# GpSimd synchronisation around the constant-row memsets of the key ring, inside a hand-scheduled attention, layer-norm and int8 linear kernel

A Trainium2 kernel in raw Bass, reviewed for correctness before it was run.

## The reference

~~~python
import numpy as np
import jax
import jax.numpy as jnp
def _softmax(x, axis=-1):
    return jax.nn.softmax(x, axis=axis)
def _gelu(x):
    return jax.nn.gelu(x, approximate=True)
def _silu(x):
    return jax.nn.silu(x)
def _sigmoid(x):
    return jax.nn.sigmoid(x)
def _layernorm(x, axis=-1, eps=1e-05):
    m = jnp.mean(x, axis=axis, keepdims=True)
    v = jnp.var(x, axis=axis, keepdims=True)
    return (x - m) / jnp.sqrt(v + eps)
def _scatter_add(tgt, idx, src, axis=0):
    return tgt.at[idx].add(src)
def _segment_sum(src, seg, n):
    return jax.ops.segment_sum(src, seg, n)
kernel_name = 'mk_seq_postln_d1_jaxref_r8_5f2a38'
def setup_inputs(seed: int=0):
    np.random.seed(seed)
    _w = jnp.asarray
    def _L0_attn_setup():
        import jax, jax.numpy as jnp
        import numpy as np
        import math
        B, L, D, H = (32, 64, 512, 32)
        HD = D // H
        key = jax.random.key(seed)
        ks = jax.random.split(key, 9)
        s = 1.0 / math.sqrt(D)
        return {'x': jax.random.normal(ks[0], (B, L, D), jnp.float32), 'Wq': jax.random.normal(ks[1], (D, D), jnp.float32) * s, 'bq': jax.random.normal(ks[2], (D,), jnp.float32) * s, 'Wk': jax.random.normal(ks[3], (D, D), jnp.float32) * s, 'bk': jax.random.normal(ks[4], (D,), jnp.float32) * s, 'Wv': jax.random.normal(ks[5], (D, D), jnp.float32) * s, 'bv': jax.random.normal(ks[6], (D,), jnp.float32) * s, 'Wo': jax.random.normal(ks[7], (D, D), jnp.float32) * s, 'bo': jax.random.normal(ks[8], (D,), jnp.float32) * s}
    _L0_attn_in = _L0_attn_setup()
    def _L0_ffn_setup():
        import jax, jax.numpy as jnp
        from jax import lax
        import numpy as np
        QMAX = 127.0
        key = jax.random.key(seed)
        k1, k2, k3, k4 = jax.random.split(key, 4)
        B, S, D_in, D_out = (4, 256, 512, 512)
        x = jax.random.normal(k1, (B, S, D_in), dtype=jnp.float32)
        weight_q = jax.random.randint(k2, (D_out, D_in), -127, 128, dtype=jnp.int32).astype(jnp.int8)
        weight_scale = (jax.random.uniform(k3, (D_out,), dtype=jnp.float32) + 0.5) * 0.01
        bias = jax.random.normal(k4, (D_out,), dtype=jnp.float32) * 0.02
        return {'x': x, 'weight_q': weight_q, 'weight_scale': weight_scale, 'bias': bias}
    _L0_ffn_in = _L0_ffn_setup()
    _d = {'L0_attn_x': _L0_attn_in['x'], 'L0_attn_Wq': _L0_attn_in['Wq'], 'L0_attn_bq': _L0_attn_in['bq'], 'L0_attn_Wk': _L0_attn_in['Wk'], 'L0_attn_bk': _L0_attn_in['bk'], 'L0_attn_Wv': _L0_attn_in['Wv'], 'L0_attn_bv': _L0_attn_in['bv'], 'L0_attn_Wo': _L0_attn_in['Wo'], 'L0_attn_bo': _L0_attn_in['bo'], 'L0_ffn_weight_q': _L0_ffn_in['weight_q'], 'L0_ffn_weight_scale': _L0_ffn_in['weight_scale'], 'L0_ffn_bias': _L0_ffn_in['bias']}
    _x0 = _d['L0_attn_x']
    _d['L0_attn_x'] = jax.random.normal(jax.random.fold_in(jax.random.key(seed), 1), (2, 512, 512), dtype=_x0.dtype)
    del _x0
    return _d
def reference(L0_attn_x, L0_attn_Wq, L0_attn_bq, L0_attn_Wk, L0_attn_bk, L0_attn_Wv, L0_attn_bv, L0_attn_Wo, L0_attn_bo, L0_ffn_weight_q, L0_ffn_weight_scale, L0_ffn_bias):
    def _L0_attn_ref(x, Wq, bq, Wk, bk, Wv, bv, Wo, bo):
        import jax, jax.numpy as jnp
        import numpy as np
        import math
        B, L, D, H = (32, 64, 512, 32)
        HD = D // H
        b, l, d = x.shape
        h, hd = (H, HD)
        q = (x @ Wq.T + bq).reshape(b, l, h, hd).transpose(0, 2, 1, 3)
        k = (x @ Wk.T + bk).reshape(b, l, h, hd).transpose(0, 2, 1, 3)
        v = (x @ Wv.T + bv).reshape(b, l, h, hd).transpose(0, 2, 1, 3)
        scores = jnp.einsum('bhqd,bhkd->bhqk', q, k) / math.sqrt(hd)
        causal = jnp.tril(jnp.ones((l, l), bool))
        scores = jnp.where(causal, scores, -jnp.inf)
        att = jax.nn.softmax(scores, axis=-1)
        out = jnp.einsum('bhqk,bhkd->bhqd', att, v)
        out = out.transpose(0, 2, 1, 3).reshape(b, l, d)
        return out @ Wo.T + bo
    def _L0_ffn_ref(x, weight_q, weight_scale, bias):
        import jax, jax.numpy as jnp
        from jax import lax
        import numpy as np
        QMAX = 127.0
        orig_shape = x.shape
        x2 = x.reshape(-1, orig_shape[-1])
        amax = jnp.max(jnp.abs(x2), axis=-1, keepdims=True)
        x_scale = jnp.maximum(amax, 1e-08) / QMAX
        x_q = jnp.clip(jnp.round(x2 / x_scale), -128.0, QMAX).astype(jnp.int8)
        acc = lax.dot_general(x_q, weight_q, (((1,), (1,)), ((), ())), preferred_element_type=jnp.int32)
        out = acc.astype(jnp.float32) * x_scale * weight_scale[None, :]
        out = out.reshape(*orig_shape[:-1], out.shape[-1]) + bias
        return out
    x = L0_attn_x
    x = _layernorm(x + _L0_attn_ref(x, L0_attn_Wq, L0_attn_bq, L0_attn_Wk, L0_attn_bk, L0_attn_Wv, L0_attn_bv, L0_attn_Wo, L0_attn_bo), axis=-1)
    x = _layernorm(x + _L0_ffn_ref(x, L0_ffn_weight_q, L0_ffn_weight_scale, L0_ffn_bias), axis=-1)
    return x
_drawn_inputs = setup_inputs
def setup_inputs(seed=0):
    import zlib
    import numpy as np
    out = dict(_drawn_inputs(seed))
    spreads = {}
    factors = {'L0_attn_bq': 6.112, 'L0_attn_bk': 64.0, 'L0_ffn_bias': 52.166}
    for name, (base, spread) in spreads.items():
        noise = np.random.default_rng([zlib.crc32(name.encode()), seed]).standard_normal(out[name].shape)
        drawn = base * np.exp(spread * noise) if base else spread * noise
        out[name] = jnp.asarray(drawn.astype(out[name].dtype))
    for name, factor in factors.items():
        out[name] = (out[name] * factor).astype(out[name].dtype)
    return out
~~~

## The kernel before

This version failed with a data race:

~~~text
RaceCondition: Serialization hazard (Pool instruction with Q7 core 6 writing SBUF partitions 96-111 then Pool instruction with Q7 core 0 writing SBUF partitions 96-111): the earlier instruction is Pool instruction #57 and engine Pool is only synchronized with Pool instructions through #8 when the current instruction issues; two Q7 cores both reading, or both writing, the same 16 SBUF partitions at the same time can corrupt data and hang the Pool engine (seen on trn2 hardware). Make the Pool engine wait for the earlier instruction's completion before it issues the current one.
Earlier instruction:
I-3533 :  PL TensorCopy wait:S[part_mid]>=16 out=[dt.bfloat16@slots_k_50_set+22016:[[24576, 128], [1, 512]]] in=[dt.bfloat16@slots_k_50_set+19968:[[24576, 128], [1, 512]]]  update:S[copies_done]++1
Current instruction:
I-3535 :  PL Memset wait:S[proj_done]>=16 out=[dt.bfloat16@kr0_73_set+196608:[[2048, 3], [1, 2048]]] mode=Const constant=16256  update:S[pool_step]++1
~~~

~~~python
from contextlib import ExitStack
import concourse.bass as bass
from concourse import mybir
F32 = mybir.dt.float32
F32R = mybir.dt.float32r
BF16 = mybir.dt.bfloat16
I8 = mybir.dt.int8
ALU = mybir.AluOpType
ACT = mybir.ActivationFunctionType
AX = mybir.AxisListType
P = 128
B, L, D = 2, 512, 512
H, HD = 32, 16
KC = D // P
T = B * L
GH = 2
NG = H // GH
S4 = GH * B
GM = P // (GH * HD)
NB = 6
RB = NB * HD
RM = 3
UNITS = 6
BIG = -3.0e38
MAGIC = 1.5 * 2.0 ** 23
KB = 1024
Q_HI, Q_MID, Q_LO = (3, 4, 5), (1, 2), (0,)
K_HI, K_MID, K_LO = (0, 2, 4), (1, 3), (5,)
def unit(u):
    return [(3, 0, 2, 512), (3, 2, 2, 512), (2, 0, 2, 384), (2, 2, 2, 384), (1, 0, 4, 256), (0, 0, 4, 128)][u]
def build(nc, xT, x, WqT, bq, WkT, bk, WvT, bv, WoT, bo, WfT, ws, fb, out):
    with ExitStack() as ctx:
        def at(name, shape, dt, offset):
            return nc.alloc_sbuf_tensor_at(name, shape, dt, offset=base + offset)
        def sem(name):
            return ctx.enter_context(nc.semaphore(name))
        base = -(-nc.sbuf_base // 32) * 32
        ctx.enter_context(nc.sbuf_tensor("arena", [P, 206 * 256], F32))
        slots_q = at("slots_q", [P, KC, NB, T], BF16, 0)
        slots_k = at("slots_k", [P, KC, NB, T], BF16, 48 * KB)
        v_all = at("v_all", [P, B * KC, D], F32, 96 * KB)
        w_hi, w_lo, x_hi, x_lo = [], [], [], []
        for w in range(2):
            w_hi.append(at(f"w_hi{w}", [P, KC, D], F32R, (112 + 16 * w) * KB))
            w_lo.append(at(f"w_lo{w}", [P, KC, D], F32R, (120 + 16 * w) * KB))
        for b in range(B):
            x_hi.append(at(f"x_hi{b}", [P, KC, L], F32R, (144 + 16 * b) * KB))
            x_lo.append(at(f"x_lo{b}", [P, KC, L], F32R, (152 + 16 * b) * KB))
        raw = [at(f"raw{i}", [P, 512], F32, (176 + 2 * i) * KB) for i in range(4)]
        full = [at(f"full{i}", [P, L], F32, (184 + 2 * i) * KB) for i in range(4)]
        bv_all = at("bv_all", [P, D], F32, 202 * KB)
        ring_at = (128, 136, 112, 120)
        qr = [at(f"qr{r}", [P, GH, T], BF16, ring_at[r] * KB) for r in range(4)]
        kr = [at(f"kr{r}", [P, GH, T], BF16, (ring_at[r] + 4) * KB) for r in range(4)]
        probs = [at(f"probs{r}", [P, S4 * 1280], F32, (144 + 20 * r) * KB) for r in range(2)]
        pv_sb = at("pv_sb", [P, L], F32, 200 * KB)
        v_ring = [at(f"v_ring{r}", [P, B * KC, GH * 2 * HD], F32, (202 + 2 * r) * KB) for r in range(2)]
        outsum = at("outsum", [P, KC, 3, T], F32, 48 * KB)
        attn_r = at("attn_r", [P, KC, 3, T], F32R, 0)
        attn_f = at("attn_f", [P, KC, 3, T], F32, 0)
        wo_raw = [at(f"wo_raw{k}", [P, D], F32, (48 + 12 * (k // 2) + 8 + 2 * (k % 2)) * KB) for k in range(KC)]
        wo_hi = at("wo_hi", [P, KC, D], F32R, 184 * KB)
        wo_lo = at("wo_lo", [P, KC, D], F32R, 192 * KB)
        wf = at("wf", [P, KC, D], BF16, (72 + 8) * KB)
        wf8 = at("wf8", [P, KC, D], I8, (84 + 8) * KB)
        bo_all = at("bo_all", [P, D], F32, (84 + 10) * KB)
        xb = at("xb", [P, T // P, D], F32, 96 * KB)
        z = [at(f"z{i}", [P, D], F32, (144 + 2 * i) * KB) for i in range(2)]
        x1 = [at(f"x1{i}", [P, D], F32, (148 + 2 * i) * KB) for i in range(3)]
        qa = [at(f"qa{i}", [P, D], F32, (154 + 2 * i) * KB) for i in range(2)]
        xq = [at(f"xq{i}", [P, D], BF16, (158 + i) * KB) for i in range(2)]
        xqT = [at(f"xqT{i}", [P, KC, P], BF16, (160 + i) * KB) for i in range(2)]
        y = [at(f"y{i}", [P, D], F32, (162 + 2 * i) * KB) for i in range(2)]
        z2 = [at(f"z2{i}", [P, D], F32, (166 + 2 * i) * KB) for i in range(2)]
        res = [at(f"res{i}", [P, D], F32, (170 + 2 * i) * KB) for i in range(2)]
        sq = at("sq", [P, D], F32, 174 * KB)
        fb_all = at("fb_all", [P, D], F32, 176 * KB)
        ws_all = at("ws_all", [P, D], F32, 178 * KB)
        def sb(name, shape, dt):
            return ctx.enter_context(nc.sbuf_tensor(name, shape, dt))
        mask = sb("mask", [P, P], BF16)
        ident = sb("ident", [P, P], BF16)
        bias_q = sb("bias_q", [P, KC], F32)
        bias_qs = sb("bias_qs", [P, KC], F32)
        bias_k = sb("bias_k", [P, KC], F32)
        negmax = [sb(f"negmax{i}", [P, S4, KC], F32) for i in range(2)]
        negrest = sb("negrest", [P, S4 * KC], F32)
        negparts = [sb(f"negparts{i}", [P, RM, S4 * KC], BF16) for i in range(2)]
        negrows = sb("negrows", [RM * S4 * KC, P], BF16)
        stat = sb("stat", [P, 8, T // P], F32)
        consts = sb("consts", [P, 2], F32)
        slot = [ctx.enter_context(nc.psum_tensor(f"slot{i}", [P, 2, 512], F32)) for i in range(3)]
        pv = ctx.enter_context(nc.psum_tensor("pv", [P, 512], F32))
        mt = ctx.enter_context(nc.psum_tensor("mt", [P, 1024], BF16))
        banks = [slot[i // 2][:, i % 2, :] for i in range(6)] + [pv[:, :], mt[:, :].bitcast(F32)]
        raw_loaded = [sem(f"raw_loaded{i}") for i in range(4)]
        consts_loaded = sem("consts_loaded")
        hi_done, split_done = sem("hi_done"), sem("split_done")
        consts_done, bias_done = sem("consts_done"), sem("bias_done")
        proj_done, full_ready = sem("proj_done"), sem("full_ready")
        part_hi, part_rest, part_mid, parts_done = sem("part_hi"), sem("part_rest"), sem("part_mid"), sem("parts_done")
        copies_done, v_done = sem("copies_done"), sem("v_done")
        staged = [sem(f"staged{r}") for r in range(4)]
        rows_set = [sem(f"rows_set{r}") for r in range(4)]
        rings_ready, vring_ready, v_copied = sem("rings_ready"), sem("vring_ready"), sem("v_copied")
        s_ready, max_done, negsplit = sem("s_ready"), sem("max_done"), sem("negsplit")
        negstep = sem("negstep")
        mt_ready, mt_copied = sem("mt_ready"), sem("mt_copied")
        t_ready, exp_done, masked = sem("t_ready"), sem("exp_done"), sem("masked")
        pv_ready, pv_copied = sem("pv_ready"), sem("pv_copied")
        out_moved_all = sem("out_moved_all")
        pool_step = sem("pool_step")
        recip_done, attn_f_done, attn_hi_done, attn_done = (
            sem("recip_done"), sem("attn_f_done"), sem("attn_hi_done"), sem("attn_done"))
        wo_loaded, late_loaded, xb_loaded, scale_loaded = sem("wo_loaded"), sem("late_loaded"), sem("xb_loaded"), sem("scale_loaded")
        wo_hi_done, wo_done, wf_done, xb_done = sem("wo_hi_done"), sem("wo_done"), sem("wf_done"), sem("xb_done")
        y1_ready, z_done, mean_done, sqs_done, std_done = (
            sem("y1_ready"), sem("z_done"), sem("mean_done"), sem("sqs_done"), sem("std_done"))
        rstd_done, x1_done, amax_done, xs_done, rs_done = (
            sem("rstd_done"), sem("x1_done"), sem("amax_done"), sem("xs_done"), sem("rs_done"))
        qa_done, clip_done, xq_done, xqT_ready, xqT_done = (
            sem("qa_done"), sem("clip_done"), sem("xq_done"), sem("xqT_ready"), sem("xqT_done"))
        y2_ready, x1b_done, y_done, z2_done, mean2_done = (
            sem("y2_ready"), sem("x1b_done"), sem("y_done"), sem("z2_done"), sem("mean2_done"))
        sqs2_done, std2_done, rstd2_done, res_done = (
            sem("sqs2_done"), sem("std2_done"), sem("rstd2_done"), sem("res_done"))
        stored = [sem(f"stored{i}") for i in range(2)]
        block = ctx.enter_context(nc.Block())
        chunks = []
        for k in range(KC):
            chunks.append((WqT, k, 0, w_hi[0], w_lo[0]))
            chunks.append((xT, k, 0, x_hi[0], x_lo[0]))
        chunks += [(xT, k, L, x_hi[1], x_lo[1]) for k in range(KC)]
        chunks += [(WkT, k, 0, w_hi[1], w_lo[1]) for k in range(KC)]
        chunks += [(WvT, k, 0, w_hi[0], w_lo[0]) for k in range(KC)]
        NC = len(chunks)
        EARLY = NC - KC
        def wait_pos(eng, s, v):
            if not isinstance(v, int) or v > 0:
                eng.wait_ge(s, v)
        def rounds(eng, first, last, body):
            if LOOPS:
                with eng.Fori(first, last) as M:
                    for r in range(4):
                        body(4 * M + r, r, M)
            else:
                for M in range(first, last):
                    for r in range(4):
                        body(4 * M + r, r, M)
        @block.sync
        def _(sp):
            for c, (src, k, col, _, _) in enumerate(chunks):
                if c >= 4:
                    sp.wait_ge(split_done, c - 3)
                sp.dma_start(raw[c % 4][:, :], src[k * P:(k + 1) * P, col:col + 512]).then_inc(raw_loaded[c % 4], 16)
                if c == 1:
                    sp.dma_start(bias_q[:, :], bq).then_inc(consts_loaded, 16)
                    sp.dma_start(bias_k[:, :], bk).then_inc(consts_loaded, 16)
                    sp.dma_start(bv_all[:, :], bv.partition_broadcast(P)).then_inc(consts_loaded, 16)
            def stage(n, r, m):
                wait_pos(sp, t_ready, UNITS * (n - 3) if not isinstance(n, int) or n >= 4 else 0)
                for hh in range(GH):
                    p0 = (GH * r + hh) * HD
                    sp.dma_start(qr[r][0:RB, hh, :], slots_q[p0:p0 + HD, m, :, :]).then_inc(staged[r], 16)
                    sp.dma_start(kr[r][0:RB, hh, :], slots_k[p0:p0 + HD, m, :, :]).then_inc(staged[r], 16)
            def set_rows(n, r):
                sp.wait_ge(mt_copied, n + 1)
                sp.dma_start(qr[r][RB:RB + RM, :, :], negrows[:, :]).then_inc(rows_set[r], 16)
            def move_out(n, r, m):
                sp.wait_ge(pv_copied, n + 1)
                for hh in range(GH):
                    for b in range(B):
                        s = B * hh + b
                        p0 = (GH * r + hh) * HD
                        sp.dma_start(outsum[p0:p0 + HD, m, 0:2, b * L:(b + 1) * L],
                                     pv_sb[32 * s:32 * s + 32, :]).then_inc(out_moved_all, 16)
            sp.wait_ge(parts_done, 16)
            sp.wait_ge(copies_done, 48)
            stage(0, 0, 0)
            stage(1, 1, 0)
            sp.wait_ge(v_done, 8)
            stage(2, 2, 0)
            stage(3, 3, 0)
            for k in range(1, 4):
                set_rows(k - 1, k - 1)
            def step(k, r, M):
                move_out(k - 4, r, M - 1)
                stage(k, r, M)
                set_rows(k - 1, (r + 3) % 4)
            rounds(sp, 1, NG // 4, step)
            move_out(NG - 4, 0, KC - 1)
            set_rows(NG - 1, 3)
            for k in range(KC):
                sp.dma_start(wo_raw[k][:, :], WoT[k * P:(k + 1) * P, :]).then_inc(wo_loaded, 16)
            sp.wait_ge(staged[3], 64 * KC)
            sp.dma_start(wf8[:, :, :], WfT.rearrange("(k p) n -> p k n", p=P)).then_inc(late_loaded, 16)
            sp.dma_start(bo_all[:, :], bo.partition_broadcast(P)).then_inc(late_loaded, 16)
            sp.wait_ge(v_copied, NG)
            sp.dma_start(xb[:, :, :], x.rearrange("(t p) n -> p t n", p=P)).then_inc(xb_loaded, 16)
            move_out(NG - 3, 1, KC - 1)
            move_out(NG - 2, 2, KC - 1)
            move_out(NG - 1, 3, KC - 1)
            sp.dma_start(fb_all[:, :], fb.partition_broadcast(P)).then_inc(scale_loaded, 16)
            sp.dma_start(ws_all[:, :], ws.partition_broadcast(P)).then_inc(scale_loaded, 16)
            for t in range(T // P):
                sp.wait_ge(res_done, t + 1)
                sp.dma_start(out[t * P:(t + 1) * P, :], res[t % 2][:, :]).then_inc(stored[t % 2], 16)
            for i in range(2):
                sp.wait_ge(stored[i], 16 * (T // P // 2))
        @block.tensor
        def _(pe):
            first_chunk = {0: lambda k: 2 * k + 2, 1: lambda k: 9 + k, 2: lambda k: 13 + k, 3: lambda k: 13 + k,
                           4: lambda k: 17 + k, 5: lambda k: 17 + k}
            for blk in range(6):
                mat, b = blk // 2, blk % 2
                w = mat % 2
                for k in range(KC):
                    pe.wait_ge(split_done, first_chunk[blk](k))
                    for t in range(4):
                        dst = banks[4 * (blk % 2) + t]
                        if k == 0 and blk >= 2:
                            pe.wait_ge(full_ready, 4 * (blk - 2) + t + 1)
                        c = slice(t * P, (t + 1) * P)
                        for n, (wa, xa) in enumerate(((w_hi, x_hi), (w_lo, x_hi), (w_hi, x_lo))):
                            if mat < 2:
                                lhsT, rhs = wa[w][:, k, c], xa[b][:, k, :]
                            else:
                                lhsT, rhs = xa[b][:, k, c], wa[w][:, k, :]
                            mm = nc.tensor.matmul(dst, lhsT, rhs, start=(k == 0 and n == 0), stop=(k == KC - 1 and n == 2))
                        if k == KC - 1:
                            mm.then_inc(proj_done, 1)
            def scores(k, r, u, peeled):
                i, s0, ns, width = unit(u)
                if u == 0:
                    pe.wait_ge(staged[r], 64 * ((k // 4 if isinstance(k, int) else 0) + 1) if isinstance(k, int) else 16 * (k - r) + 64)
                if peeled:
                    wait_pos(pe, max_done, UNITS * k + u - 2)
                wait_pos(pe, exp_done, UNITS * (k - 2) + u - 1 if not isinstance(k, int) or k >= 2 else 0)
                dst = slot[(2 * u) % 3]
                for n in range(ns):
                    s = s0 + n
                    hh, b = s // B, s % B
                    o = dst[:, n, :] if ns == 2 else dst[:, n * width // 512, (n * width) % 512:(n * width) % 512 + width]
                    nc.tensor.matmul(o[:, 0:width], qr[r][0:RB, hh, b * L + i * P:b * L + (i + 1) * P],
                                     kr[r][0:RB, hh, b * L:b * L + width], start=True, stop=False)
                    mm = nc.tensor.matmul(o[:, width - P:width], ident[:, :], mask[:, :], start=False, stop=True)
                mm.then_inc(s_ready, 1)
            def scores_t(n, r, u, max_before):
                i, s0, ns, width = unit(u)
                j = 3 - i
                if u == 0:
                    pe.wait_ge(rows_set[r], 4 * (n - r) + 16)
                pe.wait_ge(max_done, max_before)
                dst = slot[(2 * u + 1) % 3]
                for c in range(ns):
                    s = s0 + c
                    hh, b = s // B, s % B
                    o = dst[:, c, 0:width] if ns == 2 else dst[:, c * width // 512, (c * width) % 512:(c * width) % 512 + width]
                    mm = nc.tensor.matmul(o, kr[r][0:RB + RM, hh, b * L + j * P:b * L + (j + 1) * P],
                                          qr[r][0:RB + RM, hh, b * L + j * P:(b + 1) * L], start=True, stop=True)
                mm.then_inc(t_ready, 1)
            def values(n, r2, j):
                pe.wait_ge(masked, KC * n + j + 1)
                if j == 0:
                    pe.wait_ge(v_copied, n + 1)
                    wait_pos(pe, pv_copied, n)
                w = L - j * P
                off = sum(S4 * (L - jj * P) for jj in range(j))
                for s in range(S4):
                    hh, b = s // B, s % B
                    mm = nc.tensor.matmul(pv[32 * s:32 * s + 32, j * P:L], v_ring[r2][:, b * KC + j, hh * 32:hh * 32 + 32],
                                          probs[r2][:, off + s * w:off + (s + 1) * w], start=(j == 0), stop=(j == KC - 1))
                if j == KC - 1:
                    mm.then_inc(pv_ready, 1)
            def max_rows(n, r2):
                pe.wait_ge(negsplit, n + 1)
                wait_pos(pe, mt_copied, n)
                nc.tensor.transpose(mt[0:RM * S4 * KC, 0:P], negparts[r2][:, :, :].rearrange("p a b -> p (a b)"),
                                    ident[:, :]).then_inc(mt_ready, 1)
            def step(k, r, M, peeled=False, s=True, t=True, v=True, m=True):
                for u in range(UNITS):
                    if s:
                        scores(k, r, u, peeled)
                    if t:
                        scores_t(k - 2, (r + 2) % 4, u, UNITS * k + u if s else UNITS * NG)
                    if v and u >= 1 and u <= 4:
                        values(k - 3, (r + 1) % 2, u - 1)
                    if m and u == 2:
                        max_rows(k - 1, (r + 1) % 2)
            pe.wait_ge(consts_done, 2)
            pe.wait_ge(v_done, 8)
            pe.wait_ge(rings_ready, 1)
            step(0, 0, 0, True, t=False, v=False, m=False)
            step(1, 1, 0, True, t=False, v=False)
            pe.wait_ge(rings_ready, 2)
            step(2, 2, 0, True, v=False)
            step(3, 3, 0)
            rounds(pe, 1, NG // 4, step)
            step(NG, 0, 0, s=False)
            step(NG + 1, 1, 0, s=False, m=False)
            for j in range(KC):
                values(NG - 1, 1, j)
            def out_proj(t):
                if t >= 2:
                    pe.wait_ge(z_done, t - 1)
                for m in range(KC):
                    c = slice(t * P, (t + 1) * P)
                    for n, (a, w) in enumerate(((0, wo_hi), (1, wo_hi), (0, wo_lo))):
                        mm = nc.tensor.matmul(banks[t % 2], attn_r[:, m, a, c], w[:, m, :],
                                              start=(m == 0 and n == 0), stop=(m == KC - 1 and n == 2))
                mm.then_inc(y1_ready, 1)
            def int_layer(t):
                pe.wait_ge(xq_done, t + 1)
                if t >= 2:
                    pe.wait_ge(xqT_done, t - 1)
                tr = slot[1 + t % 2][:, 0, :].bitcast(BF16)
                for k in range(KC):
                    mm = nc.tensor.transpose(tr[:, k * P:(k + 1) * P], xq[t % 2][:, k * P:(k + 1) * P], ident[:, :])
                mm.then_inc(xqT_ready, 1)
                if t >= 2:
                    pe.wait_ge(y_done, t - 1)
                pe.wait_ge(xqT_done, t + 1)
                for k in range(KC):
                    mm = nc.tensor.matmul(slot[1 + t % 2][:, 1, :], xqT[t % 2][:, k, :], wf[:, k, :],
                                          start=(k == 0), stop=(k == KC - 1))
                mm.then_inc(y2_ready, 1)
            pe.wait_ge(attn_done, KC)
            pe.wait_ge(wo_done, KC)
            out_proj(0)
            pe.wait_ge(wf_done, 1)
            for t in range(1, T // P):
                out_proj(t)
                int_layer(t - 1)
            int_layer(T // P - 1)
        @block.scalar
        def _(act):
            def hi(c):
                src, k, _, to, _ = chunks[c]
                act.wait_ge(raw_loaded[c % 4], 16 * (c // 4 + 1))
                nc.scalar.activation(to[:, k, :], raw[c % 4][:, :], ACT.Copy).then_inc(hi_done, 1)
            def evacuate(blk):
                for t in range(4):
                    n = 4 * blk + t
                    act.wait_ge(proj_done, n + 1)
                    if n >= 4:
                        act.wait_ge(parts_done, n - 3)
                    if blk < 2:
                        nc.scalar.activation(full[n % 4][:, :], banks[4 * (blk % 2) + t], ACT.Identity,
                                             bias=bias_qs[:, t:t + 1], scale=HD ** -0.5).then_inc(full_ready, 1)
                    else:
                        nc.scalar.activation(full[n % 4][:, :], banks[4 * (blk % 2) + t], ACT.Identity,
                                             bias=bias_k[:, t:t + 1]).then_inc(full_ready, 1)
            for c in range(EARLY):
                hi(c)
            act.wait_ge(bias_done, 1)
            evacuate(0)
            evacuate(1)
            for c in range(EARLY, NC):
                hi(c)
            evacuate(2)
            evacuate(3)
            def exps(n, r2, u):
                i, s0, ns, width = unit(u)
                act.wait_ge(t_ready, UNITS * n + u + 1)
                off = sum(S4 * w for w in (512, 384, 256, 128)[:3 - i]) + s0 * width
                o = probs[r2][:, off:off + ns * width].rearrange("p (s w) -> p s w", w=width)
                src = slot[(2 * u + 1) % 3]
                if ns == 2:
                    a = src[:, :, 0:width]
                elif width == 256:
                    a = src[:, :, :].rearrange("p a (c w) -> p (a c) w", w=width)
                else:
                    a = src[:, 0, :].rearrange("p (c w) -> p c w", w=width)
                nc.scalar.activation(o, a, ACT.Exp).then_inc(exp_done, 1)
            def step(k, r, M, t=True, v=True, m=True):
                if t:
                    wait_pos(act, pv_ready, k - 3 if not isinstance(k, int) or k >= 4 else 0)
                    for u in range(3):
                        exps(k - 2, r % 2, u)
                if m:
                    act.wait_ge(mt_ready, k)
                    rows_free(act, k, r)
                    nc.scalar.copy(negrows[:, :], mt[0:RM * S4 * KC, 0:P]).then_inc(mt_copied, 1)
                if t:
                    for u in range(3, UNITS):
                        exps(k - 2, r % 2, u)
                if v:
                    act.wait_ge(pv_ready, k - 2)
                    wait_pos(act, out_moved_all, 64 * (k - 3))
                    nc.scalar.copy(pv_sb[:, :], pv[:, :]).then_inc(pv_copied, 1)
            def rows_free(eng, k, r):
                q = (r + 2) % 4
                if isinstance(k, int):
                    if k >= 2:
                        eng.wait_ge(rows_set[q], 16 * ((k - 2) // 4 + 1))
                else:
                    eng.wait_ge(rows_set[q], 4 * (k - r) + (16 if r >= 2 else 0))
            step(1, 1, 0, t=False, v=False)
            step(2, 2, 0, v=False)
            step(3, 3, 0)
            rounds(act, 1, NG // 4, step)
            step(NG, 0, 0)
            for k in range(KC):
                act.wait_ge(wo_loaded, 16 * KC)
                nc.scalar.activation(wo_hi[:, k, :], wo_raw[k][:, :], ACT.Copy).then_inc(wo_hi_done, 1)
            step(NG + 1, 1, 0, m=False)
            step(NG + 2, 2, 0, t=False, m=False)
            def first(t):
                act.wait_ge(mean_done, t + 1)
                nc.scalar.activation(sq[:, :], z[t % 2][:, :], ACT.Square, bias=stat[:, 0, t:t + 1],
                                     accum_out=stat[:, 1, t:t + 1]).then_inc(sqs_done, 1)
                act.wait_ge(sqs_done, t + 1)
                nc.scalar.activation(stat[:, 2, t:t + 1], stat[:, 1, t:t + 1], ACT.Sqrt, bias=consts[:, 0:1],
                                     scale=1.0 / D).then_inc(std_done, 1)
            def quant(t):
                act.wait_ge(rs_done, t + 1)
                if t >= 2:
                    act.wait_ge(xq_done, t - 1)
                nc.scalar.activation(qa[t % 2][:, :], x1[t % 3][:, :], ACT.Identity, bias=consts[:, 1:2],
                                     scale=stat[:, 4, t:t + 1]).then_inc(qa_done, 1)
            def copy_T(t):
                act.wait_ge(xqT_ready, t + 1)
                if t >= 2:
                    act.wait_ge(y2_ready, t - 1)
                nc.scalar.copy(xqT[t % 2][:, :, :].rearrange("p k t -> p (k t)"),
                               slot[1 + t % 2][:, 0, :].bitcast(BF16)[:, 0:D]).then_inc(xqT_done, 1)
            def second(t):
                act.wait_ge(mean2_done, t + 1)
                nc.scalar.activation(sq[:, :], z2[t % 2][:, :], ACT.Square, bias=stat[:, 5, t:t + 1],
                                     accum_out=stat[:, 6, t:t + 1]).then_inc(sqs2_done, 1)
                act.wait_ge(sqs2_done, t + 1)
                nc.scalar.activation(stat[:, 7, t:t + 1], stat[:, 6, t:t + 1], ACT.Sqrt, bias=consts[:, 0:1],
                                     scale=1.0 / D).then_inc(std2_done, 1)
            NT = T // P
            for i in range(NT + 2):
                if i < NT:
                    first(i)
                if 0 <= i - 1 < NT:
                    quant(i - 1)
                    copy_T(i - 1)
                if 0 <= i - 2 < NT:
                    second(i - 2)
        @block.vector
        def _(dve):
            nc.vector.memset(consts[:, 0:1], 1e-5).then_inc(consts_done, 1)
            nc.vector.memset(consts[:, 1:2], MAGIC).then_inc(bias_done, 1)
            def lo(c):
                _, k, _, h, to = chunks[c]
                dve.wait_ge(hi_done, c + 1)
                nc.vector.tensor_tensor(to[:, k, :], raw[c % 4][:, :], h[:, k, :].bitcast(F32),
                                        ALU.subtract).then_inc(split_done, 1)
            def parts(blk):
                slots, (h, m, l) = ((slots_q, (Q_HI, Q_MID, Q_LO)), (slots_k, (K_HI, K_MID, K_LO)))[blk // 2]
                c = slice((blk % 2) * L, (blk % 2 + 1) * L)
                for t in range(4):
                    n = 4 * blk + t
                    f = full[n % 4][:, :]
                    dve.wait_ge(full_ready, n + 1)
                    nc.vector.tensor_copy(slots[:, t, h[0], c], f).then_inc(part_hi, 1)
                    dve.wait_ge(part_hi, n + 1)
                    nc.vector.tensor_tensor(f, f, slots[:, t, h[0], c], ALU.subtract).then_inc(part_rest, 1)
                    dve.wait_ge(part_rest, n + 1)
                    nc.vector.tensor_copy(slots[:, t, m[0], c], f).then_inc(part_mid, 1)
                    dve.wait_ge(part_mid, n + 1)
                    nc.vector.tensor_tensor(slots[:, t, l[0], c], f, slots[:, t, m[0], c],
                                            ALU.subtract).then_inc(parts_done, 1)
            dve.wait_ge(consts_loaded, 48)
            nc.vector.tensor_scalar(bias_qs[:, :], bias_q[:, :], HD ** -0.5, None, ALU.mult).then_inc(bias_done, 1)
            for c in range(EARLY):
                lo(c)
            parts(0)
            parts(1)
            for c in range(EARLY, NC):
                lo(c)
            parts(2)
            parts(3)
            for n in range(8):
                dve.wait_ge(proj_done, 16 + n + 1)
                nc.vector.tensor_tensor(v_all[:, n, :], banks[n], bv_all[:, :], ALU.add).then_inc(v_done, 1)
            def maxima(k, r, u):
                i, s0, ns, width = unit(u)
                dve.wait_ge(s_ready, UNITS * k + u + 1)
                src = slot[(2 * u) % 3]
                if ns == 2:
                    a = src[:, :, 0:width]
                elif width == 256:
                    a = src[:, :, :].rearrange("p a (c w) -> p (a c) w", w=width)
                else:
                    a = src[:, 0, :].rearrange("p (c w) -> p c w", w=width)
                nc.vector.tensor_reduce(negmax[r % 2][:, s0:s0 + ns, i], a, AX.X, ALU.max, negate=True).then_inc(max_done, 1)
            def reciprocals(m):
                nc.vector.reciprocal(outsum[:, m, 1, :], outsum[:, m, 1, :]).then_inc(recip_done, 1)
            def step(k, r, M):
                wait_pos(dve, negsplit, k - 1)
                for u in range(UNITS):
                    maxima(k, r, u)
                if r == 3 and not (isinstance(M, int) and M == 0):
                    dve.wait_ge(out_moved_all, 256 * M)
                    reciprocals(M - 1)
            for k in range(4):
                step(k, k, 0)
            rounds(dve, 1, NG // 4, step)
            for k in range(KC):
                dve.wait_ge(wo_hi_done, k + 1)
                nc.vector.tensor_tensor(wo_lo[:, k, :], wo_raw[k][:, :], wo_hi[:, k, :].bitcast(F32),
                                        ALU.subtract).then_inc(wo_done, 1)
            dve.wait_ge(late_loaded, 32)
            nc.vector.tensor_copy(wf[:, :, :], wf8[:, :, :]).then_inc(wf_done, 1)
            dve.wait_ge(out_moved_all, 256 * KC)
            reciprocals(KC - 1)
            def residual(t):
                dve.wait_ge(y1_ready, t + 1)
                dve.wait_ge(xb_done, t + 1)
                if t >= 2:
                    dve.wait_ge(x1_done, t - 1)
                nc.vector.scalar_tensor_tensor(out=z[t % 2][:, :], in0=banks[t % 2], scalar=0.0, in1=xb[:, t, :],
                                               op0=ALU.add, op1=ALU.add, accum_out=stat[:, 0, t:t + 1]).then_inc(z_done, 1)
                dve.wait_ge(z_done, t + 1)
                nc.vector.tensor_scalar(stat[:, 0, t:t + 1], stat[:, 0, t:t + 1], -1.0 / D, None,
                                        ALU.mult).then_inc(mean_done, 1)
            def normal(t):
                dve.wait_ge(std_done, t + 1)
                nc.vector.reciprocal(stat[:, 2, t:t + 1], stat[:, 2, t:t + 1]).then_inc(rstd_done, 1)
                dve.wait_ge(rstd_done, t + 1)
                if t >= 3:
                    dve.wait_ge(z2_done, t - 2)
                nc.vector.tensor_scalar(x1[t % 3][:, :], z[t % 2][:, :], stat[:, 0, t:t + 1], stat[:, 2, t:t + 1],
                                        ALU.add, ALU.mult).then_inc(x1_done, 1)
                dve.wait_ge(x1_done, t + 1)
                nc.vector.tensor_reduce(stat[:, 3, t:t + 1], x1[t % 3][:, :], AX.X, ALU.max,
                                        apply_absolute_value=True).then_inc(amax_done, 1)
                dve.wait_ge(amax_done, t + 1)
                nc.vector.tensor_scalar(stat[:, 3, t:t + 1], stat[:, 3, t:t + 1], 1e-8, 1.0 / 127.0,
                                        ALU.max, ALU.mult).then_inc(xs_done, 1)
                dve.wait_ge(xs_done, t + 1)
                nc.vector.reciprocal(stat[:, 4, t:t + 1], stat[:, 3, t:t + 1]).then_inc(rs_done, 1)
            def clip(t):
                dve.wait_ge(qa_done, t + 1)
                nc.vector.tensor_scalar(qa[t % 2][:, :], qa[t % 2][:, :], MAGIC + 127.0, MAGIC - 128.0,
                                        ALU.min, ALU.max).then_inc(clip_done, 1)
            def dequant(t):
                dve.wait_ge(y2_ready, t + 1)
                if t == 0:
                    dve.wait_ge(scale_loaded, 32)
                nc.vector.scalar_tensor_tensor(out=y[t % 2][:, :], in0=slot[1 + t % 2][:, 1, :], scalar=stat[:, 3, t:t + 1],
                                               in1=ws_all[:, :], op0=ALU.mult, op1=ALU.mult).then_inc(y_done, 1)
                dve.wait_ge(y_done, t + 1)
                dve.wait_ge(x1b_done, t + 1)
                if t >= 2:
                    dve.wait_ge(res_done, t - 1)
                nc.vector.scalar_tensor_tensor(out=z2[t % 2][:, :], in0=y[t % 2][:, :], scalar=0.0, in1=x1[t % 3][:, :],
                                               op0=ALU.add, op1=ALU.add, accum_out=stat[:, 5, t:t + 1]).then_inc(z2_done, 1)
                dve.wait_ge(z2_done, t + 1)
                nc.vector.tensor_scalar(stat[:, 5, t:t + 1], stat[:, 5, t:t + 1], -1.0 / D, None,
                                        ALU.mult).then_inc(mean2_done, 1)
            def last(t):
                dve.wait_ge(std2_done, t + 1)
                nc.vector.reciprocal(stat[:, 7, t:t + 1], stat[:, 7, t:t + 1]).then_inc(rstd2_done, 1)
            NT = T // P
            for i in range(NT + 3):
                if i < NT:
                    residual(i)
                if 0 <= i - 1 < NT:
                    normal(i - 1)
                if 0 <= i - 3 < NT:
                    last(i - 3)
                if 0 <= i - 1 < NT:
                    clip(i - 1)
                if 0 <= i - 2 < NT:
                    dequant(i - 2)
        @block.gpsimd
        def _(pool):
            nc.gpsimd.memset(mask[:, :], 0.0).then_inc(pool_step, 1)
            nc.gpsimd.memset(ident[:, :], 0.0).then_inc(pool_step, 1)
            pool.wait_ge(pool_step, 2)
            nc.gpsimd.affine_select(out=ident[:, :], in_=ident[:, :], compare_op=ALU.not_equal, fill=1.0, base=0,
                                    pattern=[[-1, P]], channel_multiplier=1).then_inc(pool_step, 1)
            pool.wait_ge(pool_step, 3)
            nc.gpsimd.affine_select(out=mask[:, :], in_=mask[:, :], compare_op=ALU.is_ge, fill=BIG, base=0,
                                    pattern=[[-1, P]], channel_multiplier=1).then_inc(consts_done, 1)
            for blk in range(4):
                slots, (h, m) = ((slots_q, (Q_HI, Q_MID)), (slots_k, (K_HI, K_MID)))[blk // 2]
                c = slice((blk % 2) * L, (blk % 2 + 1) * L)
                for t in range(4):
                    n = 4 * blk + t
                    pool.wait_ge(part_hi, n + 1)
                    for s in h[1:]:
                        nc.gpsimd.tensor_copy(slots[:, t, s, c], slots[:, t, h[0], c]).then_inc(copies_done, 1)
                    pool.wait_ge(part_mid, n + 1)
                    nc.gpsimd.tensor_copy(slots[:, t, m[1], c], slots[:, t, m[0], c]).then_inc(copies_done, 1)
            pool.wait_ge(proj_done, 16)
            nc.gpsimd.memset(kr[0][RB:RB + RM, :, :], 1.0).then_inc(pool_step, 1)
            nc.gpsimd.memset(kr[1][RB:RB + RM, :, :], 1.0).then_inc(rings_ready, 1)
            pool.wait_ge(v_done, 8)
            nc.gpsimd.memset(kr[2][RB:RB + RM, :, :], 1.0).then_inc(pool_step, 1)
            nc.gpsimd.memset(kr[3][RB:RB + RM, :, :], 1.0).then_inc(rings_ready, 1)
            nc.gpsimd.memset(v_ring[0][:, :, :], 1.0).then_inc(vring_ready, 1)
            nc.gpsimd.memset(v_ring[1][:, :, :], 1.0).then_inc(vring_ready, 1)
            pool.wait_ge(vring_ready, 2)
            def split_max(n, r2):
                pool.wait_ge(max_done, UNITS * (n + 1))
                wait_pos(pool, mt_ready, n - 1 if not isinstance(n, int) or n >= 2 else 0)
                nm = negmax[r2][:, :, :].rearrange("p s i -> p (s i)")
                nc.gpsimd.tensor_copy(negparts[r2][:, 0, :], nm).then_inc(negstep, 1)
                pool.wait_ge(negstep, 3 * n + 1)
                nc.gpsimd.tensor_tensor(negrest[:, :], nm, negparts[r2][:, 0, :], ALU.subtract).then_inc(negstep, 1)
                pool.wait_ge(negstep, 3 * n + 2)
                nc.gpsimd.tensor_copy(negparts[r2][:, 1, :], negrest[:, :]).then_inc(negstep, 1)
                pool.wait_ge(negstep, 3 * n + 3)
                nc.gpsimd.tensor_tensor(negparts[r2][:, 2, :], negrest[:, :], negparts[r2][:, 1, :],
                                        ALU.subtract).then_inc(negsplit, 1)
            def copy_v(n, r2):
                wait_pos(pool, pv_ready, n - 1 if not isinstance(n, int) or n >= 2 else 0)
                nc.gpsimd.tensor_copy(v_ring[r2][:, :, 0:GH * 2 * HD:2], v_all[:, :, cols(n)]).then_inc(v_copied, 1)
            def cols(n):
                return slice(n * GH * HD, n * GH * HD + GH * HD) if isinstance(n, int) else bass.ds(n * (GH * HD), GH * HD)
            def zero_later(n, r2, j, u):
                pool.wait_ge(exp_done, UNITS * n + u)
                w = L - j * P
                off = sum(S4 * (L - jj * P) for jj in range(j))
                v = probs[r2][:, off:off + S4 * w].rearrange("p (s w) -> p s w", w=w)[:, :, 0:P]
                nc.gpsimd.affine_select(out=v, in_=v, compare_op=ALU.is_ge, fill=0.0, base=0,
                                        pattern=[[0, S4], [1, P]], channel_multiplier=-1).then_inc(masked, 1)
            def normalise(m):
                pool.wait_ge(recip_done, m + 1)
                nc.gpsimd.tensor_tensor(attn_f[:, m, 2, :], outsum[:, m, 0, :], outsum[:, m, 1, :],
                                        ALU.mult).then_inc(attn_f_done, 1)
                pool.wait_ge(attn_f_done, m + 1)
                nc.gpsimd.tensor_copy(attn_r[:, m, 0, :], attn_f[:, m, 2, :]).then_inc(attn_hi_done, 1)
                pool.wait_ge(attn_hi_done, m + 1)
                nc.gpsimd.tensor_tensor(attn_r[:, m, 1, :], attn_f[:, m, 2, :], attn_r[:, m, 0, :].bitcast(F32),
                                        ALU.subtract).then_inc(attn_done, 1)
            def step(k, r, M, t=True, m=True):
                if m:
                    split_max(k - 1, (r + 1) % 2)
                if t:
                    copy_v(k - 2, r % 2)
                    for j, u in ((0, 2), (1, 4), (2, 5), (3, 6)):
                        zero_later(k - 2, r % 2, j, u)
                if r == 3 and not (isinstance(M, int) and M == 0):
                    normalise(M - 1)
            step(1, 1, 0, t=False)
            step(2, 2, 0)
            step(3, 3, 0)
            rounds(pool, 1, NG // 4, step)
            step(NG, 0, 0)
            step(NG + 1, 1, 0, m=False)
            NT = T // P
            pool.wait_ge(late_loaded, 32)
            pool.wait_ge(xb_loaded, 16)
            for t in range(3):
                nc.gpsimd.tensor_tensor(xb[:, t, :], xb[:, t, :], bo_all[:, :], ALU.add).then_inc(xb_done, 1)
            normalise(KC - 1)
            for t in range(3, NT):
                nc.gpsimd.tensor_tensor(xb[:, t, :], xb[:, t, :], bo_all[:, :], ALU.add).then_inc(xb_done, 1)
            pool.wait_ge(scale_loaded, 32)
            for i in range(NT + 2):
                if i < NT:
                    t = i
                    pool.wait_ge(clip_done, t + 1)
                    if t >= 2:
                        pool.wait_ge(xqT_ready, t - 1)
                    nc.gpsimd.tensor_scalar(xq[t % 2][:, :], qa[t % 2][:, :], -MAGIC, None, ALU.add).then_inc(xq_done, 1)
                    nc.gpsimd.tensor_tensor(x1[t % 3][:, :], x1[t % 3][:, :], fb_all[:, :], ALU.add).then_inc(x1b_done, 1)
                if 0 <= i - 2 < NT:
                    t = i - 2
                    pool.wait_ge(rstd2_done, t + 1)
                    if t >= 2:
                        pool.wait_ge(stored[t % 2], 16 * (t // 2))
                    nc.gpsimd.tensor_scalar(res[t % 2][:, :], z2[t % 2][:, :], stat[:, 5, t:t + 1], stat[:, 7, t:t + 1],
                                            ALU.add, ALU.mult).then_inc(res_done, 1)
LOOPS = False
def kernel(**inputs):
    import numpy as np
    import concourse.bacc as bacc
    from concourse.bass_utils import run_bass_kernel_spmd
    nc = bacc.Bacc("TRN2", target_bir_lowering=False, num_devices=1)
    a = {k: np.asarray(v) for k, v in inputs.items()}
    x = a["L0_attn_x"].reshape(T, D)
    columns = lambda v: v.reshape(KC, P).T
    laid = {
        "xT": x.T, "x": x,
        "WqT": a["L0_attn_Wq"].T, "bq": columns(a["L0_attn_bq"]),
        "WkT": a["L0_attn_Wk"].T, "bk": columns(a["L0_attn_bk"]),
        "WvT": a["L0_attn_Wv"].T, "bv": a["L0_attn_bv"],
        "WoT": a["L0_attn_Wo"].T, "bo": a["L0_attn_bo"],
        "WfT": a["L0_ffn_weight_q"].T, "ws": a["L0_ffn_weight_scale"], "fb": a["L0_ffn_bias"],
    }
    arrays, args = {}, []
    for name, v in laid.items():
        v = np.ascontiguousarray(v)
        arrays[f"in_{name}"] = v
        args.append(nc.dram_tensor(f"in_{name}", v.shape, mybir.dt.from_np(v.dtype), kind="ExternalInput").ap())
    args.append(nc.dram_tensor("out", (T, D), F32, kind="ExternalOutput").ap())
    build(nc, *args)
    r = run_bass_kernel_spmd(nc, [arrays], core_ids=[0])
    return r.results[0]["out"].reshape(B, L, D)
~~~

## The change

The change puts waits around the four 3-partition memsets that fill the constant rows of `kr`, because those run on a different Q7 core from the one that serves partitions 96-111 in full-width Pool instructions. Pool now waits for all 48 slot copies before the first memset and for all four memsets before the full-width `v_ring` fills. All four memsets count on `rings_ready`, and TensorE's waits move from 1 and 2 to 2 and 4 to match. The rest of the pipeline (split-precision projections, rotating PSUM slots for scores and transposed scores, value matmuls, output projection, norms, quantised layer) is unchanged.

~~~diff
--- before.py
+++ after.py
@@ -288,12 +288,12 @@
                     if m and u == 2:
                         max_rows(k - 1, (r + 1) % 2)
             pe.wait_ge(consts_done, 2)
             pe.wait_ge(v_done, 8)
-            pe.wait_ge(rings_ready, 1)
+            pe.wait_ge(rings_ready, 2)
             step(0, 0, 0, True, t=False, v=False, m=False)
             step(1, 1, 0, True, t=False, v=False)
-            pe.wait_ge(rings_ready, 2)
+            pe.wait_ge(rings_ready, 4)
             step(2, 2, 0, True, v=False)
             step(3, 3, 0)
             rounds(pe, 1, NG // 4, step)
             step(NG, 0, 0, s=False)
@@ -587,14 +587,16 @@
                     for s in h[1:]:
                         nc.gpsimd.tensor_copy(slots[:, t, s, c], slots[:, t, h[0], c]).then_inc(copies_done, 1)
                     pool.wait_ge(part_mid, n + 1)
                     nc.gpsimd.tensor_copy(slots[:, t, m[1], c], slots[:, t, m[0], c]).then_inc(copies_done, 1)
+            pool.wait_ge(copies_done, 48)
             pool.wait_ge(proj_done, 16)
-            nc.gpsimd.memset(kr[0][RB:RB + RM, :, :], 1.0).then_inc(pool_step, 1)
+            nc.gpsimd.memset(kr[0][RB:RB + RM, :, :], 1.0).then_inc(rings_ready, 1)
             nc.gpsimd.memset(kr[1][RB:RB + RM, :, :], 1.0).then_inc(rings_ready, 1)
             pool.wait_ge(v_done, 8)
-            nc.gpsimd.memset(kr[2][RB:RB + RM, :, :], 1.0).then_inc(pool_step, 1)
+            nc.gpsimd.memset(kr[2][RB:RB + RM, :, :], 1.0).then_inc(rings_ready, 1)
             nc.gpsimd.memset(kr[3][RB:RB + RM, :, :], 1.0).then_inc(rings_ready, 1)
+            pool.wait_ge(rings_ready, 4)
             nc.gpsimd.memset(v_ring[0][:, :, :], 1.0).then_inc(vring_ready, 1)
             nc.gpsimd.memset(v_ring[1][:, :, :], 1.0).then_inc(vring_ready, 1)
             pool.wait_ge(vring_ready, 2)
             def split_max(n, r2):
~~~

## The check

The check is the build for the chip, then a run in the instruction-level simulator with its race detector on. The run must end, and the outputs must be finite and agree with the reference within bounds. The ways it can end:

A. it passes
B. a data race: two accesses to the same memory (SBUF, PSUM or DRAM) that nothing orders, a PSUM bank conflict among them
C. a semaphore race: a wait that different increments can meet, or an increment or clear that is not ordered with a wait and can change what the wait sees
D. deadlock or hang: instructions wait on each other for ever, whether the build finds the cycle, the simulator stops, or the run times out
E. NaN or inf turns up in an output or on the way
F. wrong values: finite, but they differ from the reference by more than the check allows
G. a read of memory that was never written or still holds another tile's data, or an access out of bounds
H. the build refuses the kernel: no space, an operand or instruction that the hardware rules do not allow, or a check of the builder such as low-precision accumulation
I. the chip stops the program with an error

## The review, before the run

**The edit**

- `copies_done`: 16 tiles × (2 hi copies + 1 mid copy) = 48, so `pool.wait_ge(copies_done, 48)` can be met. It orders every full-width copy before the memset of `kr[0][RB:RB + RM]`.
- The four ring memsets share one start partition, hence one Q7 core, and need no waits among themselves. `pool.wait_ge(rings_ready, 4)` orders them before the full-width `v_ring` memsets. Every other Pool instruction is 128 partitions wide.
- `rings_ready` is raised only by Pool, to 4. TensorE waits for 2 (`kr[0]`, `kr[1]`), then 4. `pool_step` is only needed up to 3. There is no cycle: the memsets depend on `proj_done` 16 and `v_done` 8, both raised before TensorE waits here.
- Overlays: `kr[0]`, `kr[1]` lie on `w_hi[1]`, `w_lo[1]`, free at `proj_done` 16. `kr[2]`, `kr[3]` and `v_ring[0]` lie on `w_hi[0]`, `w_lo[0]` and `bv_all`, free at `v_done` 8.

The old run stopped at the first ring memset, so everything after it is untested.

**Steady state, checked safe**

- Staging: four DMAs raise `staged[r]` by 64 per group. Reuse waits for `t_ready` 6(n-3), so the T reads of group n-4 are over.
- `negrows`: `rows_free` waits for the DMA of group k-2. `negparts` is guarded by `mt_ready`, `mt` by `mt_copied`.
- `probs` and `v_ring` are reused after `pv_ready`; `pv_sb` after `out_moved_all`, with one group in flight.
- `outsum` over `slots_k` and `attn_f` over `slots_q` touch only staged chunks.
- Mask: the `ident` × `mask` matmul accumulates on columns its own `start=True` matmul has just written. BIG fits bf16.

**PSUM slots: the least trusted place**

S unit u uses `slot[(2 * u) % 3]`; T unit u uses `slot[(2 * u + 1) % 3]`. Interleaved, the order is 0,1,2,0,1,2. T_u follows S_{u-1} in its slot, covered by `max_done` 6k+u. S_u follows T_{u-2}, covered by `exp_done` 6(k-2)+u-1. The peeled steps 0 to 2 also work out.

The drain steps `step(NG, 0, 0, s=False)` and `step(NG + 1, 1, 0, s=False, m=False)` skip `scores`. The only `exp_done` wait on TensorE is inside `scores`. `scores_t` waits for `rows_set` and `max_done` 96 and nothing else. T units alone use slots 1,0,2,1,0,2, so from T(14,1) on each now follows another T unit that ScalarE must have read.

- T(14,1) writes slot 0, last holding T(13,4). Freeing it needs `exp_done` 83. The last such wait, in S(15,5), gives 6·13+4 = 82. `rows_set` for group 14 comes from `mt_copied` 15, which ScalarE raises after only exps(13,0..2). `pv_copied` 13 would prove it, but `values(13, ..., 0)` waits for that after T(14,1).
- T(14,2) writes slot 2 over T(13,5). By then `values(13, ..., 0)` has waited for `pv_copied` 13, so this is ordered.
- T(14,3) writes slot 1 over T(14,0). It needs `exp_done` 85. TensorE's waits in between (`masked` 53 and 54, `v_copied` 14, `pv_copied` 13, `negsplit` 16, `mt_copied` 15) all concern earlier exps.
- T(14,4) and T(14,5) repeat the fault, and step 17 repeats it for group 15.

Timing may hide it: the fp32 value matmuls are slow, so ScalarE may really finish first and the numbers may be right. The detector's earlier message judges by what an engine is synchronised with, not by luck. Nothing orders ScalarE's PSUM read before TensorE's overwrite of the same banks.

**After attention**

`wo_raw`, `wf`, `xb` and the late tiles land in freed space. The double and triple buffers of `z`, `x1`, `qa` and `res` have waits. The MAGIC rounding could flip a few quantised values, a small effect.

Chances: A 8%, B 83%, C 2%, D 2%, E 1%, F 2%, G 1%, H 1%, I 0%.

Forecast: B

## The result

The version failed with a data race.

~~~text
PsumBankConflict: PSUM bank conflict (core 0): PE WRITE(slot0) and the earlier Activation READ(slot0) both use PSUM bank 0, partitions 0-31, and nothing orders them: the earlier instruction is Activation instruction #146 and engine PE is only synchronized with Activation instructions through #145. Two engines may not access one 2048-byte PSUM bank within the same 32-partition quadrant at the same time, reads included and whether or not their bytes overlap (here partitions 0-127 on Activation and 0-127 on PE): the bank is one single-ported RAM per partition and the hardware does not arbitrate. On trn2 the NEFF runs to completion and NRT reports TRAINIUM_NC_ERROR_TYPE_PSUM_COLLISION (NRT_EXEC_COMPLETED_WITH_ERR, code 1004), a colliding read can return corrupted data and a colliding Activation or DVE write is mostly dropped; measured for every pairing of a PE write, an Activation read or write and a DVE read or write in one block, clean across quadrants and across banks. Order the two with a semaphore wait, or put them on different banks. (neuron-cc's scheduler fences such pairs, in a pass concourse does not run; Tile serializes the accesses to each PSUM bank.)
Prior Instruction I-2642 : ACT Activation wait:S[t_ready]>=83 out=[dt.float32@probs1_78_set+3584:[[5120, 128], [1, 1024]]] in=[dt.float32@slot0_set:[[1024, 128], [1, 1024]], 0, 1, 0] func=ActivationFunctionType.Exp  update:S[exp_done]++1
Current Instruction I-1992 :  PE Matmult wait:S[max_done]>=96 out=[dt.float32@slot0_set:[[1024, 128], [1, 512]]] in=[dt.bfloat16@qr2_71_set+1024:[[2048, 99], [1, 512]], dt.bfloat16@kr2_75_set+1024:[[2048, 99], [1, 128]]] start_tensor_calc=True stop_tensor_calc=True tile_size=(128, 128) tile_position=(0, 0) 
~~~

## The repair

A later version passed the same check. Against the failing version:

~~~diff
--- before.py
+++ after.py
@@ -245,12 +245,14 @@
                                      kr[r][0:RB, hh, b * L:b * L + width], start=True, stop=False)
                     mm = nc.tensor.matmul(o[:, width - P:width], ident[:, :], mask[:, :], start=False, stop=True)
                 mm.then_inc(s_ready, 1)
-            def scores_t(n, r, u, max_before):
+            def scores_t(n, r, u, max_before, last):
                 i, s0, ns, width = unit(u)
                 j = 3 - i
                 if u == 0:
                     pe.wait_ge(rows_set[r], 4 * (n - r) + 16)
                 pe.wait_ge(max_done, max_before)
+                if last:
+                    pe.wait_ge(exp_done, UNITS * n + u - 2)
                 dst = slot[(2 * u + 1) % 3]
                 for c in range(ns):
                     s = s0 + c
@@ -282,7 +284,7 @@
                     if s:
                         scores(k, r, u, peeled)
                     if t:
-                        scores_t(k - 2, (r + 2) % 4, u, UNITS * k + u if s else UNITS * NG)
+                        scores_t(k - 2, (r + 2) % 4, u, UNITS * k + u if s else UNITS * NG, not s)
                     if v and u >= 1 and u <= 4:
                         values(k - 3, (r + 1) % 2, u - 1)
                     if m and u == 2:
~~~

## Which parts matter

Each of these was run through the same check:

- the repair without its part at lines 254 to 254 (from `dst = slot[(2 * u + 1) % 3]`) of the failing version: failed with a data race, as before

## Why

TensorE and ScalarE share three PSUM slots for the scores. A score unit writes `dst = slot[(2 * u) % 3]`, and a transposed unit writes `dst = slot[(2 * u + 1) % 3]`. ScalarE reads each transposed unit in `exps` and counts it on `exp_done`. Write T(n,u) for a transposed unit, number 6n+u, and S(k,u) for a score unit.

With both kinds running, the slots go 0,1,2,0,1,2. T(n,u) lands where S(k,u-1) was, with k = n+2. That score unit had already waited for `exp_done` at `UNITS * (k - 2) + u - 1`, which for unit u-1 is 6n+u-2. This is exactly the count that frees the slot of T(n,u-3). So `scores_t` could do with `pe.wait_ge(max_done, max_before)` alone, because the `exp_done` wait was made for it inside `scores`.

The two steps with `s=False` drop `scores`, and the `exp_done` wait goes with it. The wait on `max_done` becomes `UNITS * NG` = 96 and adds nothing about ScalarE's reads.

The message matches this count. The earlier instruction waits `S[t_ready]>=83`, and 6·13+4+1 = 83, so it is `exps` of group 13, unit 4. Its source is slot (2·4+1)%3 = 0, and its output offset 3584 is 4·512 + 4·384.

The current matmul waits `S[max_done]>=96`, reads `qr2` and `kr2`, and starts at offset 1024 (`hh` = 1). It is the first matmul of T(14,1), in slot 3%3 = 0.

The slot needs `exp_done` 83. TensorE's last such wait, in S(15,5), was for 6·13+4 = 82. ScalarE has issued 20 splits, 16 evacuations, 82 exps, 15 copies to `negrows` and 12 to `pv_sb` by exp(13,3), which makes 145. The next is #146, the unordered read. `rows_set[2]` does not help, since of group 13's exps `mt_copied` 15 follows only (13,0) to (13,2). `pv_copied` 13 would prove the read is over, but `values(13, ...)` waits for it after T(14,1).

The changed lines, around `rings_ready` and `copies_done`, have nothing to do with this. The drain code is the same in the version before, whose run was stopped by the Pool hazard.

The repair adds `pe.wait_ge(exp_done, UNITS * n + u - 2)` when `last` is set. For T(14,1) that is 83. Three T units make one turn of the slots, so 6n+u-2 is the exact count for every unit of the drain, and it equals what `scores` used to give. It cures the fault: `exp_done` is raised by the activation that does the read, so TensorE really waits for that read.

The run without the part at line 254, where the wait goes in, failed with a data race as before. The new parameter in `def scores_t(n, r, u, max_before, last)` and the argument `not s` only carry the flag; neither was run alone.

By count T(14,3), T(14,4), T(14,5) and most of group 15 have the same gap. No run reports them one by one, since the check stops at the first. Whether the failing version would have given wrong numbers is not settled either.

## On a chip

It could do harm on a chip if the two accesses meet in time. The Trainium skill's page on PSUM says that a TensorE write and a ScalarE read on the same bank and quadrant are not arbitrated: the run ends with status 1004 and colliding reads mostly get wrong data. By the code, a TensorE write that came first would also make `exps` read group 14's scores for group 13's; whether the real timing ever allows either is not shown.

## The review in hindsight

The review was right, and on the very pair of instructions the tool named. The deciding step was to leave the steady-state proof behind and ask what remains of it in the drain: "The only `exp_done` wait on TensorE is inside `scores`." It then recounted the slot order for T units alone and set the needed 83 against the 82 that S(15,5) gives; the tool's #146 and #145 are those two exps.

It also closed the tempting ways out, showing that `rows_set` reaches back only to exps(13,0) to (13,2) and that `pv_copied` 13 is waited for one call too late. It separated T(14,2), which is ordered, from its neighbours.

Its remark that timing may hide the fault was not worked out in times and is still open. No real flaw shows in the step that led to the forecast.

## What to carry to other kernels

When a pipeline's drain or fill drops one stage, list the waits that lived inside that stage and ask who else relied on them. Here the transposed scores depended on a wait made by the score unit before them in the slot rotation.

Recount the slot rotation for the shortened step: the previous user of a bank can change, and with it the semaphore count that frees it.

When a change removes the error at which a run stopped, the code after that point has not been tested by that run and needs a full reading, even if the diff does not touch it.
